# A change to a kernel

A Trainium2 kernel in raw Bass. Each change is traced through the code before it is run; then its result is given, and at the end why.

## The inputs

From the reference program:

~~~python
kernel_name = 'mk_decoder_postln_d1_seqx_r4_4b40fe'
~~~

The reference program's inputs, by name, type and shape:

~~~text
x: float32 [4, 1024, 256]
ctx_1024: float32 [4, 64, 256]
L0_attn_Wq: float32 [256, 256]
L0_attn_bq: float32 [256]
L0_attn_Wk: float32 [256, 256]
L0_attn_bk: float32 [256]
L0_attn_Wv: float32 [256, 256]
L0_attn_bv: float32 [256]
L0_attn_Wo: float32 [256, 256]
L0_attn_bo: float32 [256]
L0_xattn_Wq: float32 [256, 256]
L0_xattn_bq: float32 [256]
L0_xattn_Wkv: float32 [512, 256]
L0_xattn_bkv: float32 [512]
L0_xattn_Wo: float32 [256, 256]
L0_xattn_bo: float32 [256]
L0_ffn_ln1_w: float32 [256]
L0_ffn_ln1_b: float32 [256]
L0_ffn_w_qkv: float32 [256, 768]
L0_ffn_w_proj: float32 [256, 256]
L0_ffn_ln2_w: float32 [256]
L0_ffn_ln2_b: float32 [256]
L0_ffn_gate_w: float32 [256, 8]
L0_ffn_gate_b: float32 [8]
L0_ffn_w1: float32 [8, 256, 1024]
L0_ffn_w2: float32 [8, 1024, 256]
~~~

## The kernel

This version passes the check below. Parts that the changes do not touch are left out, as marked.

~~~python
from contextlib import ExitStack
import numpy as np
import concourse.bass as bass
from concourse import mybir
F32 = mybir.dt.float32
BF16 = mybir.dt.bfloat16
I32 = mybir.dt.int32
U32 = mybir.dt.uint32
ALU = mybir.AluOpType
ACT = mybir.ActivationFunctionType
AX = mybir.AxisListType
ds = bass.ds
B, S, D, H = 4, 1024, 256, 16
DK = D // H
P = 128
TPB = S // P
NT = B * TPB
# ... lines 18 to 23 left out
class Chain:
    def __init__(self, eng, sem, base=0):
        self.eng, self.sem, self.base, self.n = eng, sem, base, 0
    def link(self, ins):
        self.n += 1
        ins.then_inc(self.sem, 1)
        self.eng.wait_ge(self.sem, self.base + self.n)
def autocorrelation(nc, ctx, t, dram):
    def sb(name, shape, dt=F32):
        return ctx.enter_context(nc.sbuf_tensor("sb_" + name, shape, dt))
    def sem(name):
        return ctx.enter_context(nc.semaphore(name))
    X, ps = t["X"], t["ps"]
# ... lines 37 to 81 left out
    fold_steps, cross_steps, corr_steps, dve_steps, sort_steps = (sem("a_" + n) for n in (
# ... lines 83 to 85 left out
    with nc.Block() as block:
# ... lines 87 to 120 left out
        def _(pe):
# ... lines 122 to 134 left out
            def batch(b, last):
                pe.wait_ge(spectrum_T, 6 * (b + 1))
                for f in range(8):
                    r, q = f // 4, f % 4
                    if f < 4 and f % 2 == 0:
                        pe.wait_ge(corr_done, 2 + KT * b - 1 + f // 2)
                    elif f >= 4:
                        pe.wait_ge(qk_copied, 8 * b + f - 3)
                    for k in range(KT):
                        mm = pe.matmul(ps[4 + f % 4][:, :], xfT[:, k, r, q * P:(q + 1) * P], w_qk[:, k, :],
                                       start=(k == 0), stop=(k == KT - 1 and f != 3))
                    if f == 3:
                        mm = pe.matmul(ps[7][:, :], f0[:, :], b_qk[:, :], start=False, stop=True)
                    mm.then_inc(qk_done, 1)
                if not last:
                    forward(b + 1)
                pe.wait_ge(cross_done, b + 2)
                for c in range(KT):
                    cs = slice(c * P, (c + 1) * P)
                    for n, f in enumerate((0, 1, 4, 5)):
                        pe.matmul(ps[4 + 2 * c][:, :], cross[:, f, cs], inv_odd[:, n, :], start=(n == 0), stop=(n == 3))
                    for h in range(2):
                        for n in range(2):
                            mm = pe.matmul(ps[5 + 2 * c][:, h * 256:(h + 1) * 256], cross[:, 2 + h + 4 * n, cs],
                                           inv_even[:, 2 * h + n, :], start=(n == 0), stop=(n == 1))
                    mm.then_inc(inv_done, 1)
# ... lines 161 to 204 left out
        def _(act):
# ... lines 206 to 215 left out
            def batch(b, last):
                act.wait_ge(cross_done, b + 1)
                for f in range(8):
                    act.wait_ge(qk_done, 8 * b + f + 1)
                    act.activation(qk[:, f, :], ps[4 + f % 4][:, :], ACT.Identity).then_inc(qk_copied, 1)
                if not last:
                    turned(b + 1)
# ... lines 223 to 245 left out
        def _(dve):
# ... lines 247 to 255 left out
            def batch(b, last):
                if not last:
                    dve.wait_ge(spectrum, 4 * (b + 1))
                    folding(b + 1)
                dve.wait_ge(qk_copied, 8 * (b + 1))
                ch = Chain(dve, cross_steps, 4 * b)
                qr, kr, qi, ki = qk[:, 0:4, 0:D], qk[:, 0:4, D:2 * D], qk[:, 4:8, 0:D], qk[:, 4:8, D:2 * D]
                dve.tensor_tensor(cross[:, 4:8, :], qi, kr, ALU.mult)
                ch.link(dve.tensor_tensor(prod[:, :, :], qr, ki, ALU.mult))
                ch.link(dve.tensor_tensor(cross[:, 4:8, :], cross[:, 4:8, :], prod[:, :, :], ALU.subtract))
                dve.tensor_tensor(cross[:, 0:4, :], qr, kr, ALU.mult)
                ch.link(dve.tensor_tensor(prod[:, :, :], qi, ki, ALU.mult))
                ch.link(dve.tensor_tensor(cross[:, 0:4, :], cross[:, 0:4, :], prod[:, :, :], ALU.add))
                dve.tensor_copy(cross[0:1, 7, :], prod[0:1, 3, :])
                dve.tensor_tensor(cross[0:1, 3, :], qk[0:1, 3, 0:D], qk[0:1, 3, D:2 * D],
                                  ALU.mult).then_inc(cross_done, 1)
                ch = Chain(dve, corr_steps, 2 * KT * b)
                for c in range(KT):
                    dve.wait_ge(inv_done, KT * b + c + 1)
                    ch.link(dve.tensor_copy(prod[:, c, :], ps[5 + 2 * c][:, 256:512]))
                    dve.tensor_tensor(uv[:, c, 0, :], ps[5 + 2 * c][:, 0:256], prod[:, c, :], ALU.add)
                    ch.link(dve.tensor_tensor(uv[:, c, 1, :], prod[:, c, :], ps[5 + 2 * c][:, 0:256], ALU.subtract))
                    odd = ps[4 + 2 * c][:, :].rearrange("p (r n) -> p r n", r=2)
                    row = corr[:, ds(b * KT + c, 1), :].rearrange("p o (a r n) -> p (o a) r n", a=2, r=2)
                    dve.tensor_tensor(row[:, 0], uv[:, c, :, :], odd, ALU.add)
                    dve.tensor_tensor(row[:, 1], uv[:, c, :, :], odd, ALU.subtract).then_inc(corr_done, 1)
# ... lines 282 to 285 left out
            with dve.Fori(0, B - 1) as b:
                batch(b, False)
            batch(B - 1, True)
            ch = Chain(dve, dve_steps)
            dve.wait_ge(corr_done, 2 + G)
            for g in range(G):
                last = dve.max(m8[:, g, :], corr[:, g, :])
            ch.link(last)
            ch.link(dve.tensor_tensor(d8[:, :, :], m8[:, :, :], m8[:, :, 0:1].broadcast_to([P, G, TOP]), ALU.subtract))
            dve.sem_inc(diffs, 1)
            ch.link(dve.tensor_reduce(tail[:, 0:1], d8[:, :, TOP - 1], AX.X, ALU.max))
            dve.tensor_scalar(tail[:, 1:2], tail[:, 0:1], EXP_ZERO, None, ALU.is_ge).then_inc(tail_local, 1)
            dve.wait_ge(v_in, 80)
            for c in range(KT):
                dve.wait_ge(v_copied, c + 1)
                dve.tensor_tensor(
                    vblk[:, c, :, :].rearrange("p b (h i) -> p b h i", h=8),
                    vT[:, c, :].rearrange("p (b i) -> p b i", b=B).unsqueeze(2).broadcast_to([P, B, 8, DK]),
                    head_mask[:, :].unsqueeze(1).unsqueeze(3).broadcast_to([P, B, 8, DK]), ALU.mult).then_inc(vblk_done, 1)
# ... lines 305 to 307 left out
            ch.link(dve.tensor_reduce(wsum[:, :], e8[:, :, :], AX.X, ALU.add))
            ch.link(dve.reciprocal(wrec[:, :], wsum[:, :]))
            dve.wait_ge(zeroed, 2)
            ch.link(dve.tensor_tensor(w_sort[:, :, 0:TOP], e8[:, :, :],
                                      wrec[:, :].unsqueeze(2).broadcast_to([P, G, TOP]), ALU.mult))
# ... lines 313 to 315 left out
            with dve.If(general > 0):
                gs = Chain(dve, sort_steps)
                gs.link(dve.tensor_scalar(neg_m[:, :], m8[:, :, 0], -1.0, None, ALU.mult))
                STEPS = S // TOP
                for g in range(G):
                    with dve.Fori(0, STEPS) as i:
                        st = Chain(dve, sort_steps, 1 + g * STEPS * 2 + i * 2)
                        st.link(dve.max(cur8[:, :], corr[:, g, :]))
                        dve.tensor_copy(w_sort[:, g, ds(i * TOP, TOP)], cur8[:, :])
                        st.link(dve.match_replace(corr[:, g, :], cur8[:, :], corr[:, g, :], LOWEST))
                    dve.sem_inc(sorted_done, 1)
                for g in range(G):
                    dve.wait_ge(gen_exps, g + 1)
                    gs2 = Chain(dve, sort_steps, 1 + G * STEPS * 2 + g)
                    gs2.link(dve.reciprocal(wrec[:, g:g + 1], wsum[:, g:g + 1]))
                    dve.tensor_scalar(w_sort[:, g, :], w_sort[:, g, :], wrec[:, g:g + 1], None,
                                      ALU.mult).then_inc(gen_weights, 1)
                for b in range(B):
                    for i in range(1, TPB):
                        n = b * (TPB - 1) + i - 1
                        dve.wait_ge(gen_y, n + 1)
                        dve.tensor_tensor(X[:, b * TPB + i, :], X[:, b * TPB + i, :], ps[n % 4][:, 0:D],
                                          ALU.add).then_inc(gen_added, 1)
                dve.wait_ge(gen_added, B * (TPB - 1))
                dve.nop()
            dve.sem_inc(weights, 1)
            for b in range(B):
                dve.wait_ge(y_done, b + 1)
# ... lines 344 to 356 stand in the diff
def cross_attention(nc, ctx, t, dram):
    def sb(name, shape, dt=F32):
        return ctx.enter_context(nc.sbuf_tensor("sb_b_" + name, shape, dt))
    def sem(name):
        return ctx.enter_context(nc.semaphore("b_" + name))
    X, ps, pz, ident, neg_half = t["X"], t["ps"], t["pz"], t["ident"], t["neg_half"]
    C = dram["ctxT"].shape[1] // B
    HP = H // 2
# ... lines 365 to 375 left out
    ones_row = sb("ones_row", [1, P])
# ... lines 377 to 379 left out
    stats = sb("stats", [P, TPB, 6])
    mv = sb("mv", [P, TPB, 2])
    rstd = sb("rstd", [P, TPB])
    xs = sb("xs", [P, TPB, D])
# ... lines 384 to 391 left out
    w_in = sem("w_in")
    zeroed, k_done, k_copied, v_done = sem("zeroed"), sem("k_done"), sem("k_copied"), sem("v_done")
    kblk_done, vblk_done = sem("kblk_done"), sem("vblk_done")
    dve_steps = sem("dve_steps")
    spare = t["spare"]
    var_done, rstd_done, xs_done, xT_done, xT_copied, q_done, q_copied = (sem(n) for n in (
        "var_done", "rstd_done", "xs_done", "xT_done", "xT_copied", "q_done", "q_copied"))
    scores, shifted, probs, probsT, probsT_copied, pv, y_done, yT_done, yT_copied, out_done, res_done = (
        sem(n) for n in ("scores", "shifted", "probs", "probsT", "probsT_copied", "pv", "y_done", "yT_done",
                         "yT_copied", "out_done", "res_done"))
    loads = [
# ... lines 403 to 413 left out
    with nc.Block() as block:
# ... lines 415 to 504 left out
        def _(act):
# ... lines 506 to 516 left out
            with act.Fori(0, B) as b:
# ... lines 518 to 526 left out
                for s in range(TPB + 2):
# ... lines 528 to 540 left out
                    if s < TPB:
                        act.wait_ge(shifted, n0 + s + 1)
                        act.activation(pr[:, s % 2, :, :], pr[:, s % 2, :, :], ACT.Exp,
                                       scale=float(DK) ** -0.5).then_inc(probs, 1)
        @block.vector
        def _(dve):
# ... lines 547 to 555 left out
            LINKS = 3 + 2 * TPB
            with dve.Fori(0, B) as b:
                n0 = b * TPB
                ch = Chain(dve, dve_steps, b * LINKS)
                tiles = X[:, ds(n0, TPB), :]
# ... lines 561 to 563 left out
                for n in range(TPB):
                    tp = dve.tensor_scalar(xs[:, n, :], tiles[:, n, :], mv[:, n, 0:1], rstd[:, n:n + 1],
                                           ALU.subtract, ALU.mult)
                tp.then_inc(xs_done, 1)
                for s in range(TPB + 2):
                    u, v = s - 1, s - 2
                    if s < TPB:
# ... lines 571 to 575 left out
                        dve.tensor_tensor(pr[:, s % 2, :, :], sc,
                                          mx[:, s % 2, :].unsqueeze(2).broadcast_to([P, H, C]), ALU.subtract).then_inc(shifted, 1)
                    if 0 <= u < TPB:
                        dve.wait_ge(pv, n0 + u + 1)
                        o = ps[6][:, 0:H * (DK + 1)].rearrange("p (h d) -> p h d", h=H)
                        ch.link(dve.reciprocal(rec[:, u % 2, :], o[:, :, DK]))
                        if u >= 2:
                            dve.wait_ge(yT_done, n0 + u - 1)
                        dve.tensor_tensor(y[:, u % 2, :].rearrange("p (h d) -> p h d", h=H), o[:, :, 0:DK],
                                          rec[:, u % 2, :].unsqueeze(2).broadcast_to([P, H, DK]), ALU.mult).then_inc(y_done, 1)
                    if 0 <= v < TPB:
                        dve.wait_ge(out_done, n0 + v + 1)
                        dve.tensor_tensor(tiles[:, v, :], xs[:, v, :], ps[7][:, D:2 * D], ALU.add).then_inc(res_done, 1)
                dve.wait_ge(res_done, 1 + n0 + TPB)
            assert ch.n == LINKS, ch.n
def project_qkv(nc, ctx, t, dram):
    def sb(name, shape, dt=F32):
        return ctx.enter_context(nc.sbuf_tensor("sb_c_" + name, shape, dt))
    def sem(name):
        return ctx.enter_context(nc.semaphore("c_" + name))
    X, ps, pz, ident, neg_half, v_all = t["X"], t["ps"], t["pz"], t["ident"], t["neg_half"], t["v_all"]
# ... lines 597 to 599 left out
    stats = sb("stats", [P, TPB, 6])
    mv = sb("mv", [P, TPB, 2])
    rstd = sb("rstd", [P, TPB])
    xs = sb("xs", [P, TPB, D])
    xT = sb("xT", [P, KT, S])
    parts = sb("parts", [P, 2, 3, S], BF16)
    rest = sb("rest", [P, 2, S])
    w_in, dve_steps = sem("w_in"), sem("dve_steps")
    spare = t["spare"]
    var_done, rstd_done, xs_done, xT_done, xT_copied = (sem(n) for n in (
        "var_done", "rstd_done", "xs_done", "xT_done", "xT_copied"))
    qk_done, high_done, rest_done, mid_done, low_done = (sem(n) for n in (
        "qk_done", "high_done", "rest_done", "mid_done", "low_done"))
    stored = [sem("stored0"), sem("stored1")]
    v_done, v_copied = sem("v_done"), sem("v_copied")
    U = 2 * KT
    loads = [(w[:, :, :], dram["w_qkv"].rearrange("(k p) n -> p k n", p=P)),
             (ln_w[:, :], dram["ln1_w"]), (ln_b[:, :], dram["ln1_b"])]
    with nc.Block() as block:
        @block.sync
        def _(sp):
            for q in stored:
                sp.sem_inc(q, 16)
            for dst, src in loads:
                sp.dma_start(dst, src).then_inc(w_in, 16)
            with sp.Fori(0, B) as b:
                for u in range(U):
                    dst = (dram["q_parts"], dram["k_parts"])[u // KT]
                    sp.wait_ge(high_done, U * b + u + 1)
                    sp.wait_ge(mid_done, U * b + u + 1)
                    sp.wait_ge(low_done, U * b + u + 1)
                    for i in range(3):
                        sp.dma_start(dst[i, ds(b * D + (u % KT) * P, P), :], parts[:, u % 2, i, :]).then_inc(stored[u % 2], 16)
            for q in stored:
# ... lines 634 to 651 stand in the diff
            with pe.Fori(0, B) as b:
                pe.wait_ge(xs_done, 2 * (b + 1))
                pe.wait_ge(v_copied, 1 + TPB // 2 * b)
                for n in range(TPB):
                    for k in range(KT):
                        tr = pe.transpose(ps[2 * (n // 4) + k][:, n % 4 * P:(n % 4 + 1) * P],
                                          xs[:, n, k * P:(k + 1) * P], ident[:, :])
                    if n % 4 == 3:
                        tr.then_inc(xT_done, 1)
                pe.wait_ge(xT_copied, 4 * (b + 1))
                for u in range(U):
                    if u >= 2:
                        pe.wait_ge(rest_done, 1 + U * b + u - 1)
                    else:
                        pe.wait_ge(rest_done, 1 + U * b)
# ... lines 667 to 670 left out
                    mm.then_inc(qk_done, 1)
                for n in range(TPB // 2):
                    for r in range(2):
                        i = 2 * n + r
                        for k in range(KT):
                            mm = pe.matmul(ps[n][:, r * D:(r + 1) * D], xT[:, k, i * P:(i + 1) * P],
                                           w[:, k, 2 * D:3 * D], start=(k == 0), stop=(k == KT - 1))
                    mm.then_inc(v_done, 1)
        @block.scalar
# ... lines 680 to 685 stand in the diff
                    for k in range(KT):
                        act.activation(xT[:, k, h * 512:(h + 1) * 512], ps[2 * h + k][:, :], ACT.Identity,
                                       bias=ln_b[:, k:k + 1], scale=ln_w[:, k:k + 1]).then_inc(xT_copied, 1)
                for u in range(U):
                    act.wait_ge(qk_done, U * b + u + 1)
# ... lines 691 to 696 stand in the diff
                                   ps[n][:, :].rearrange("p (r h d) -> p h r d", r=2, h=H), ACT.Identity).then_inc(v_copied, 1)
# ... lines 698 to 716 stand in the diff
                        dve.wait_ge(low_done, U * b + u - 1)
                    dve.scalar_tensor_tensor(out=rest[:, u % 2, :],
# ... lines 719 to 726 stand in the diff
    def sem(name):
        return ctx.enter_context(nc.semaphore("m_" + name))
    ps, ident, v_all, y_all = t["ps"], t["ident"], t["v_all"], t["y_all"]
    HEADS = B * H
    R = 6 * DK
    NB = 4
    q_s = sb("q", [R + 3, NB, S], BF16)
    k_s = sb("k", [R + 3, NB, S], BF16)
    v_s = sb("v", [P, 2, TPB, 32])
    pT = sb("pT", [P, 4, S])
    mx2 = sb("mx2", [P, 2, TPB, 2])
    neg_mx = sb("neg_mx", [P, 2, TPB])
    mxT = sb("mxT", [TPB, P])
    mx_rest = sb("mx_rest", [TPB, P])
    mx_parts = sb("mx_parts", [TPB, 2, 3, P], BF16)
    y_raw = sb("y_raw", [P, 256])
    rec = sb("rec", [P, 8])
    q_in = [sem(f"qk_in{i}") for i in range(NB)]
    max_in = [sem(f"max_in{i}") for i in range(NB)]
# ... lines 746 to 753 stand in the diff
            body(s, s, s // NB, 0)
        with eng.Fori(1, HEADS // NB) as it:
            for q in range(NB):
                body(it * NB + q, q, it, None)
        for s in range(HEADS, HEADS + 3):
            body(s, s % NB, s // NB, HEADS)
    def has(s, lag, edge):
        return edge is None or 0 <= s - lag < HEADS
    def turn(par, it, lag):
        return (par - lag) % NB, it + 1 - (1 if par < lag else 0)
    with nc.Block() as block:
        @block.sync
        def _(sp):
            def load(g, i):
                for dst, src, rows in ((q_s, "q_parts", ((0, 3), (0, 2), (0, 1))), (k_s, "k_parts", (0, 1, 2))):
                    at = 0
                    for n, r in zip((3, 2, 1), rows):
                        for j in range(n):
                            part = (r[0] + j) if src == "q_parts" else r
                            sp.dma_start(dst[at:at + DK, i, :], dram[src][part, ds(g * DK, DK), :]).then_inc(q_in[i], 16)
                            at += DK
            load(0, 0)
            def slot(s, par, it, edge):
                if has(s, -1, edge):
                    if not (edge == 0 and s + 1 < NB):
                        sp.wait_ge(scores2, 2 * TPB * (s + 2 - NB))
                    load(s + 1, (par + 1) % NB)
                if has(s, 1, edge):
                    i, _ = turn(par, it, 1)
                    sp.wait_ge(split_done, s)
                    for r in range(3):
                        sp.dma_start(q_s[R + r:R + r + 1, i, :].rearrange("o (t n) -> o t n", t=TPB),
                                     mx_parts[:, (par - 1) % 2, r, :]).then_inc(max_in[i], 16)
            for s in range(NB):
                slot(s, s, 0, 0)
            with sp.Fori(1, HEADS // NB - 1) as it:
                for q in range(NB):
                    slot(it * NB + q, q, it, None)
# ... lines 792 to 794 left out
        def _(pool):
            pool.memset(v_s[:, :, :, DK + 1:32], 0.0).then_inc(set_up, 1)
            pool.memset(v_s[:, :, :, DK:DK + 1], 1.0).then_inc(set_up, 1)
            pool.wait_ge(set_up, 3)
            def slot(s, par, it, edge):
                if has(s, 2, edge):
                    if not (edge == 0 and s - 4 < 0):
                        pool.wait_ge(pv, TPB * (s - 3))
# ... lines 803 to 808 stand in the diff
            pe.wait_ge(set_up, 3)
            def free_bank(read, g, par, j, edge):
                n = 2 * TPB * par + j
                if n == 0:
                    need = 2 * TPB * g
                elif n < 3:
                    need = 0
                else:
                    need = 2 * TPB * g + j - 2
                if not isinstance(need, int) or need > 0:
                    pe.wait_ge(read, need)
                return n % 3
            def sums(e, par2, m, edge_first):
                if m == 0 and not edge_first:
                    pe.wait_ge(y_copied, e)
                pe.wait_ge(exped, 2 * TPB * e + 2 * (m + 1))
# ... lines 825 to 828 left out
                mm.then_inc(pv, 1)
            def slot(s, par, it, edge):
                one, two, three = has(s, 0, edge), has(s, 2, edge), has(s, 3, edge)
                if one:
                    i, use = turn(par, it, 0)
                    pe.wait_ge(q_in[i], 12 * 16 * use)
                if two:
                    i2, use2 = turn(par, it, 2)
                for k in range(TPB):
                    if one:
                        for h in range(2):
                            j = 2 * k + h
                            bank = free_bank(maxed, s, par, j, edge)
                            pe.matmul(ps[bank][:, :], q_s[0:R, i, k * P:(k + 1) * P],
                                      k_s[0:R, i, h * 512:(h + 1) * 512], start=True, stop=True).then_inc(scores1, 1)
                    if two:
                        e = s - 2
                        if k == 0:
                            pe.wait_ge(max_in[i2], 48 * use2)
                            pe.wait_ge(v_in, e + 1)
                        for h in range(2):
                            j = 2 * k + h
                            bank = 3 + free_bank(exped, e, par, j, edge)
                            mm = pe.matmul(ps[bank][:, :], k_s[:, i2, k * P:(k + 1) * P],
                                           q_s[:, i2, h * 512:(h + 1) * 512], start=True, stop=True)
                            mm.then_inc(scores2, 1)
                    if k < 2:
                        if three:
                            sums(s - 3, (par - 3) % 2, TPB - 2 + k, False)
                    elif two:
                        sums(s - 2, par % 2, k - 2, edge == 0 and s == 2)
                    if k == 1 and has(s, 1, edge):
                        pe.wait_ge(neg_done, s)
                        if not (edge == 0 and s < 4):
                            pe.wait_ge(y_stored, s - 3)
                        pe.transpose(ps[7][0:TPB, 0:P], neg_mx[:, (par - 1) % 2, :], ident[:, :]).then_inc(mxT_done, 1)
                    if k == 4 and three:
                        pe.wait_ge(y_copied, s - 2)
                        if has(s, 1, edge):
                            pe.wait_ge(mxT_read, s)
                        else:
                            pe.wait_ge(y_stored, s - 3)
                        for r in range(2):
                            tr = pe.transpose(ps[7][:, r * P:(r + 1) * P], y_raw[:, r * P:(r + 1) * P], ident[:, :])
                        tr.then_inc(yT_done, 1)
            slots(pe, slot)
        @block.scalar
        def _(act):
            def slot(s, par, it, edge):
                two, three = has(s, 2, edge), has(s, 3, edge)
                for k in range(TPB):
                    if two:
                        e = s - 2
                        for h in range(2):
                            j = 2 * k + h
                            act.wait_ge(scores2, 2 * TPB * e + j + 1)
                            if h == 0 and not (edge == 0 and s == 2 and k < 4):
# ... lines 886 to 891 stand in the diff
                            act.wait_ge(yT_done, s - 3)
                        act.activation(y_raw[:, :], ps[6][:, 0:256], ACT.Identity).then_inc(y_copied, 1)
            slots(act, slot)
        @block.vector
        def _(dve):
# ... lines 897 to 934 stand in the diff
        return ctx.enter_context(nc.sbuf_tensor("sb_g_" + name, shape, dt))
    def sem(name):
        return ctx.enter_context(nc.semaphore("g_" + name))
    X, Z, ps, pz, ident, neg_half, y_all, logits = (t[n] for n in (
        "X", "Z", "ps", "pz", "ident", "neg_half", "y_all", "logits"))
    E = dram["gate_w"].shape[1]
    w = sb("w", [P, KT, D])
    w_gate = sb("w_gate", [P, KT, E])
    b_gate = sb("b_gate", [1, E])
    ln_w = sb("ln_w", [P, KT])
    ln_b = sb("ln_b", [P, KT])
    ones_row = sb("ones_row", [1, P])
    zeros = sb("zeros", [P, D])
    stats = sb("stats", [P, TPB, 6])
    mv = sb("mv", [P, TPB, 2])
    rstd = sb("rstd", [P, TPB])
# ... lines 951 to 953 left out
    zs = sb("zs", [P, TPB, D])
    zT = sb("zT", [P, KT, S])
    w_in, dve_steps, ready, cleared = sem("w_in"), sem("dve_steps"), sem("ready"), sem("cleared")
    ys_done, yT_done, yT_copied, out_done, res_done = (sem(n) for n in (
        "ys_done", "yT_done", "yT_copied", "out_done", "res_done"))
    spare, x3_added = t["spare"], sem("x3_added")
    var_done, rstd_done, zs_done, z_kept, zT_done, zT_copied, logits_done, logits_copied = (sem(n) for n in (
        "var_done", "rstd_done", "zs_done", "z_kept", "zT_done", "zT_copied", "logits_done", "logits_copied"))
    loads = [(w[:, :, :], dram["w_proj"].rearrange("(k p) n -> p k n", p=P)),
             (w_gate[:, :, :], dram["gate_w"].rearrange("(k p) n -> p k n", p=P)),
             (b_gate[:, :], dram["gate_b"]), (ln_w[:, :], dram["ln2_w"]), (ln_b[:, :], dram["ln2_b"])]
    with nc.Block() as block:
        @block.sync
        def _(sp):
            for dst, src in loads:
                sp.dma_start(dst, src).then_inc(w_in, 16)
            sp.wait_ge(ready, 2)
            sp.dma_start(dram["sorted"].rearrange("(j p) d -> p j d", p=P),
                         zeros[:, :].unsqueeze(1).broadcast_to([P, dram["sorted"].shape[0] // P, D])).then_inc(cleared, 16)
# ... lines 973 to 998 stand in the diff
                    for k in range(KT):
                        tr = pe.transpose(ps[2 * (n // 4) + k][:, n % 4 * P:(n % 4 + 1) * P],
                                          ys[:, n, k * P:(k + 1) * P], ident[:, :])
                    if n % 4 == 3:
                        tr.then_inc(yT_done, 1)
# ... lines 1004 to 1014 stand in the diff
                        tr = pe.transpose(ps[2 * (n // 4) + k][:, n % 4 * P:(n % 4 + 1) * P],
                                          zs[:, n, k * P:(k + 1) * P], ident[:, :])
                    if n % 4 == 3:
# ... lines 1018 to 1066 stand in the diff
    def sem(name):
        return ctx.enter_context(nc.semaphore("r_" + name))
    ps, logits, dest, owner, Z = (t[n] for n in ("ps", "logits", "dest", "owner", "Z"))
    E = dram["gate_w"].shape[1]
    J = dram["sorted"].shape[0] // P
    before = sb("before", [P, P])
    every = sb("every", [P, P])
    prefer = sb("prefer", [P, E])
    starts = sb("starts", [P, NT])
# ... lines 1076 to 1090 left out
    w_in, ones_set, hot_done, counted, steps, dest_done, scattered = (sem(n) for n in (
        "w_in", "ones_set", "hot_done", "counted", "steps", "dest_done", "scattered"))
    loads = [(before[:, :], dram["before"]), (prefer[:, :], dram["prefer"]), (starts[:, :], dram["starts"]),
             (block_no[:, :], dram["block_no"])]
    with nc.Block() as block:
        @block.sync
        def _(sp):
            for dst, src in loads:
                sp.dma_start(dst, src).then_inc(w_in, 16)
        @block.gpsimd
        def _(pool):
            pool.memset(every[:, :], 1.0).then_inc(ones_set, 1)
            pool.wait_ge(dest_done, 1)
            for n in range(NT):
                pool.indirect_dma_start(dram["sorted"], bass.IndirectOffsetOnAxis(ap=dest[:, n:n + 1], axis=0),
                                        Z[:, n, :], None).then_inc(scattered, 16)
            pool.wait_ge(scattered, 16 * NT)
        @block.tensor
        def _(pe):
            pe.wait_ge(w_in, 16 * len(loads))
# ... lines 1111 to 1116 left out
        def _(dve):
            dve.wait_ge(w_in, 16 * len(loads))
            ch = Chain(dve, steps)
            def over_e(ap):
                return ap.unsqueeze(2).broadcast_to([P, NT, E])
            ch.link(dve.tensor_reduce(best[:, :], logits[:, :, :], AX.X, ALU.max))
            ch.link(dve.tensor_tensor(hot[:, :, :], logits[:, :, :], over_e(best[:, :]), ALU.is_equal))
# ... lines 1124 to 1153 left out
def experts(nc, ctx, t, dram):
    def sb(name, shape, dt=F32):
        return ctx.enter_context(nc.sbuf_tensor("sb_e_" + name, shape, dt))
    def sem(name):
        return ctx.enter_context(nc.semaphore("e_" + name))
    ps, pz, ident, owner = (t[n] for n in ("ps", "pz", "ident", "owner"))
    E, _, HID = dram["w1"].shape
    HT = HID // P
    J = dram["sorted"].shape[0] // P
    W = 3
# ... lines 1164 to 1175 left out
    stored = [sem(f"stored{i}") for i in range(W)]
    xT_done, xT_copied, h_done, h_copied, y_done, y_copied = (sem(n) for n in (
# ... lines 1178 to 1180 left out
    with nc.Block() as block:
# ... lines 1182 to 1212 left out
        def _(pe):
            def turn(j, it, q):
                pe.wait_ge(rows_in[q], 16 * (it + 1))
                pe.wait_ge(xT_copied, 2 * j)
                for k in range(KT):
                    tr = pe.transpose(ps[7][:, k * P:(k + 1) * P], x_in[:, q, k * P:(k + 1) * P], ident[:, :])
                tr.then_inc(xT_done, 1)
# ... lines 1220 to 1286 left out
def finish(nc, ctx, t, dram, out):
    def sb(name, shape, dt=F32):
        return ctx.enter_context(nc.sbuf_tensor("sb_f_" + name, shape, dt))
    def sem(name):
        return ctx.enter_context(nc.semaphore("f_" + name))
    X, dest, Y, neg_half = (t[n] for n in ("X", "dest", "Z", "neg_half"))
    stats = sb("stats", [P, TPB, 6])
    mv = sb("mv", [P, TPB, 2])
    rstd = sb("rstd", [P, TPB])
    gathered = [sem(f"gathered{b}") for b in range(B)]
    spare = t["spare"]
    summed, dve_steps, var_done, rstd_done, normed, stored = (sem(n) for n in (
        "summed", "dve_steps", "var_done", "rstd_done", "normed", "stored"))
    with nc.Block() as block:
# ... lines 1301 to 1312 left out
        def _(dve):
            ch = Chain(dve, dve_steps)
            for b in range(B):
                dve.wait_ge(gathered[b], 16 * TPB)
                tiles = X[:, b * TPB:(b + 1) * TPB, :]
# ... lines 1318 to 1321 left out
                for n in range(TPB):
                    tp = dve.tensor_scalar(tiles[:, n, :], tiles[:, n, :], mv[:, n, 0:1], rstd[:, n:n + 1],
# ... lines 1324 to 1331 left out
def decoder(nc, dram, out):
    E = dram["gate_w"].shape[1]
# ... lines 1334 to 1338 left out
    with ExitStack() as ctx:
        def sb(name, shape, dt=F32):
            return ctx.enter_context(nc.sbuf_tensor(name, shape, dt))
        t = {}
        pz = ctx.enter_context(nc.psum_tensor("banks", [P, 8, 512], F32))
        t["pz"], t["ps"] = pz, [pz[:, i, :] for i in range(8)]
        t["X"] = sb("X", [P, NT, D])
        t["ident"] = sb("ident_sb", [P, P])
        t["neg_half"] = sb("neg_half", [P, TPB])
        t["spare"] = ctx.enter_context(nc.semaphore("spare"))
# ... lines 1349 to 1360 left out
        with ExitStack() as attention:
            t["y_all"] = attention.enter_context(nc.sbuf_tensor("y_all", [P, B * H, TPB, DK], F32))
            with ExitStack() as own:
                t["v_all"] = own.enter_context(nc.sbuf_tensor("v_all", [P, B * H, TPB, DK], F32))
# ... lines 1365 to 1368 left out
            t["Z"] = attention.enter_context(nc.sbuf_tensor("Z", [P, NT, D], F32))
            t["logits"] = attention.enter_context(nc.sbuf_tensor("logits", [P, NT, E], F32))
            t["dest"] = attention.enter_context(nc.sbuf_tensor("dest", [P, NT], U32))
            t["owner"] = attention.enter_context(nc.sbuf_tensor("owner", [1, J], I32))
# ... lines 1373 to 1395 left out
def kernel(**inputs):
# ... lines 1397 to 1403 left out
    E = f["L0_ffn_gate_w"].shape[1]
# ... lines 1405 to 1442 left out
~~~

## The check

Each version is built for the chip and then run in the instruction-level simulator with its race detector on. The run must end, and the outputs must be finite and agree with the reference within bounds. A version can fail by a data race, a semaphore race, a deadlock, NaN or inf, wrong values, a read of memory that it has not written, or a refusal by the build. The simulator fills memory that was never written with NaN and refuses most reads of bytes that still belong to an earlier tile. The race detector takes semaphore waits and drains, with what follows from them, as order. Queue order serves between TensorE's matmuls and transposes, except in the row-tile case below; on another engine it does not order a compute instruction's write after an earlier compute instruction's read, whatever the distance. It also counts as data races, when nothing orders them, two engines on one PSUM bank and 32-partition quadrant, reads included; two matmuls from different row tiles of one tiling mode into one bank and quadrant; and two Pool instructions in which different Q7 cores both read or both write the same 16 partitions, the cores being counted from each operand's start partition. A wait on an engine's compute instruction covers its earlier compute instructions. Most reads of SBUF or PSUM bytes last written under another tensor's name are refused, padding included.

## Change 1, to the kernel above

~~~diff
--- before.py
+++ after.py
@@ -344,13 +344,13 @@
                 dve.tensor_tensor(X[:, b * TPB, :], X[:, b * TPB, :], ps[4 + b][:, 0:D], ALU.add)
 def alone(eng, spare):
     eng.sem_inc(spare, 1)
-def layer_stats(dve, ch, tiles, stats, mv, spare):
+def layer_stats(dve, ch, tiles, stats, mv, spare, count=TPB):
     alone(dve, spare)
-    for n in range(TPB):
+    for n in range(count):
         last = dve.bn_stats(stats[:, n, :], tiles[:, n, :])
     ch.link(last)
     alone(dve, spare)
-    for n in range(TPB):
+    for n in range(count):
         last = dve.bn_aggr(mv[:, n, :], stats[:, n, :])
     ch.link(last)
     ch.link(dve.tensor_scalar(mv[:, :, 1], mv[:, :, 1], EPS, None, ALU.add))
@@ -634,18 +634,21 @@
                 sp.wait_ge(q, 16 + 3 * 16 * B * U // 2)
         @block.gpsimd
         def _(pool):
-            with pool.Fori(0, B) as b:
-                for r in range(2):
-                    pool.wait_ge(var_done, 2 * b + r + 1)
-                    pool.tensor_tensor(rstd[:, :], mv[:, :, 1], neg_half[:, :], ALU.pow).then_inc(rstd_done, 1)
+            def scale(b, r):
+                pool.wait_ge(var_done, 2 * b + r + 1)
+                pool.tensor_tensor(rstd[:, :], mv[:, :, 1], neg_half[:, :], ALU.pow).then_inc(rstd_done, 1)
+            def units(b, last):
                 for u in range(U):
-                    pool.wait_ge(rest_done, 1 + U * b + u + 1)
-                    pool.wait_ge(stored[u % 2], 16 + 48 * (U // 2 * b + u // 2))
-                    alone(pool, spare)
-                    pool.tensor_copy(parts[:, u % 2, 1, :], rest[:, u % 2, :]).then_inc(mid_done, 1)
+                    if u % 2 == 0 and not last:
+                        scale(b + 1, u // 2)
                     pool.wait_ge(mid_done, U * b + u + 1)
                     pool.tensor_tensor(parts[:, u % 2, 2, :], rest[:, u % 2, :], parts[:, u % 2, 1, :],
                                        ALU.subtract).then_inc(low_done, 1)
+            scale(0, 0)
+            scale(0, 1)
+            with pool.Fori(0, B - 1) as b:
+                units(b, False)
+            units(B - 1, True)
         @block.tensor
         def _(pe):
             pe.wait_ge(w_in, 16 * len(loads))
@@ -680,6 +683,9 @@
         def _(act):
             act.sem_inc(v_copied, 1)
             act.wait_ge(w_in, 16 * len(loads))
+            def middle(b, u):
+                act.wait_ge(rest_done, 1 + U * b + u + 1)
+                act.activation(parts[:, u % 2, 1, :], rest[:, u % 2, :], ACT.Identity).then_inc(mid_done, 1)
             with act.Fori(0, B) as b:
                 for h in range(2):
                     act.wait_ge(xT_done, 2 * b + h + 1)
@@ -691,6 +697,9 @@
                     act.wait_ge(stored[u % 2], 16 + 48 * (U // 2 * b + u // 2))
                     act.activation(parts[:, u % 2, 0, :], pz[:, 4 + 2 * (u % 2):6 + 2 * (u % 2), :].rearrange("p q n -> p (q n)"),
                                    ACT.Identity, scale=float(DK) ** -0.5 if u < KT else 1.0).then_inc(high_done, 1)
+                    if u >= 1:
+                        middle(b, u - 1)
+                middle(b, U - 1)
                 for n in range(TPB // 2):
                     act.wait_ge(v_done, TPB // 2 * b + n + 1)
                     act.activation(v_all[:, ds(b * H, H), 2 * n:2 * n + 2, :],
@@ -698,19 +707,18 @@
         @block.vector
         def _(dve):
             dve.sem_inc(rest_done, 1)
-            LINKS = 6
-            with dve.Fori(0, B) as b:
-                ch = Chain(dve, dve_steps, b * LINKS)
+            def norm(b, r):
+                ch = Chain(dve, dve_steps, 6 * b + 3 * r)
                 tiles = X[:, ds(b * TPB, TPB), :]
-                for r in range(2):
-                    layer_stats(dve, ch, tiles, stats, mv, spare)
-                    dve.sem_inc(var_done, 1)
-                    dve.wait_ge(rstd_done, 2 * b + r + 1)
-                    for n in range(TPB):
-                        tp = dve.tensor_scalar((tiles, xs)[r][:, n, :], tiles[:, n, :], mv[:, n, 0:1], rstd[:, n:n + 1],
-                                               ALU.subtract, ALU.mult)
-                    tp.then_inc(xs_done, 1)
-                    dve.wait_ge(xs_done, 2 * b + r + 1)
+                layer_stats(dve, ch, tiles, stats, mv, spare)
+                dve.sem_inc(var_done, 1)
+                dve.wait_ge(rstd_done, 2 * b + r + 1)
+                for n in range(TPB):
+                    tp = dve.tensor_scalar((tiles, xs)[r][:, n, :], tiles[:, n, :], mv[:, n, 0:1], rstd[:, n:n + 1],
+                                           ALU.subtract, ALU.mult)
+                tp.then_inc(xs_done, 1)
+                dve.wait_ge(xs_done, 2 * b + r + 1)
+            def units(b, last):
                 for u in range(U):
                     dve.wait_ge(high_done, U * b + u + 1)
                     if u >= 2:
@@ -719,8 +727,14 @@
                                              in0=pz[:, 4 + 2 * (u % 2):6 + 2 * (u % 2), :].rearrange("p q n -> p (q n)"),
                                              scalar=float(DK) ** -0.5 if u < KT else 1.0, in1=parts[:, u % 2, 0, :],
                                              op0=ALU.mult, op1=ALU.subtract).then_inc(rest_done, 1)
+                    if u % 2 == 0 and not last:
+                        norm(b + 1, u // 2)
                 dve.wait_ge(low_done, U * (b + 1))
-            assert ch.n == LINKS, ch.n
+            norm(0, 0)
+            norm(0, 1)
+            with dve.Fori(0, B - 1) as b:
+                units(b, False)
+            units(B - 1, True)
 def self_attention(nc, ctx, t, dram):
     def sb(name, shape, dt=F32):
         return ctx.enter_context(nc.sbuf_tensor("sb_m_" + name, shape, dt))
@@ -746,8 +760,8 @@
     set_up, v_in, scores1, maxed, neg_done, mxT_done, mxT_read, split_done = (sem(n) for n in (
         "set_up", "v_in", "scores1", "maxed", "neg_done", "mxT_done", "mxT_read", "split_done"))
     y_rec, spare = sem("y_rec"), t["spare"]
-    scores2, exped, pv, y_copied, yT_done, y_stored, dve_steps = (sem(n) for n in (
-        "scores2", "exped", "pv", "y_copied", "yT_done", "y_stored", "dve_steps"))
+    scores2, exped, pv, y_copied, yT_done, y_stored, pool_steps = (sem(n) for n in (
+        "scores2", "exped", "pv", "y_copied", "yT_done", "y_stored", "pool_steps"))
     LINKS1 = 3
     def slots(eng, body):
         for s in range(NB):
@@ -803,6 +817,19 @@
                     alone(pool, spare)
                     pool.tensor_copy(v_s[:, par % 2, :, 0:DK],
                                      v_all[:, ds(s - 2, 1), :, :].rearrange("p o n d -> p (o n) d")).then_inc(v_in, 1)
+                if has(s, 1, edge):
+                    c = Chain(pool, pool_steps, (s - 1) * LINKS1)
+                    mp = mx_parts[:, (par - 1) % 2, :, :]
+                    i, use = turn(par, it, 3)
+                    if not (edge == 0 and s < 3):
+                        pool.wait_ge(max_in[i], 48 * use)
+                    pool.wait_ge(mxT_read, s)
+                    alone(pool, spare)
+                    c.link(pool.tensor_copy(mp[:, 0, :], mxT[:, :]))
+                    c.link(pool.tensor_tensor(mx_rest[:, :], mxT[:, :], mp[:, 0, :], ALU.subtract))
+                    alone(pool, spare)
+                    c.link(pool.tensor_copy(mp[:, 1, :], mx_rest[:, :]))
+                    pool.tensor_tensor(mp[:, 2, :], mx_rest[:, :], mp[:, 1, :], ALU.subtract).then_inc(split_done, 1)
             slots(pool, slot)
         @block.tensor
         def _(pe):
@@ -886,6 +913,11 @@
                                 act.wait_ge(pv, TPB * e + k - 3)
                             act.activation(pT[:, k % 4, h * 512:(h + 1) * 512], ps[3 + (2 * TPB * par + j) % 3][:, :],
                                            ACT.Exp).then_inc(exped, 1)
+                    if k == 2 and has(s, 1, edge):
+                        act.wait_ge(mxT_done, s)
+                        if not (edge == 0 and s < 2):
+                            act.wait_ge(split_done, s - 1)
+                        act.activation(mxT[:, :], ps[7][0:TPB, 0:P], ACT.Identity).then_inc(mxT_read, 1)
                     if k == 1 and three:
                         act.wait_ge(pv, TPB * (s - 2))
                         if not (edge == 0 and s == 3):
@@ -897,38 +929,25 @@
             dve.memset(k_s[R:R + 3, :, :], 1.0).then_inc(set_up, 1)
             def slot(s, par, it, edge):
                 one, three = has(s, 0, edge), has(s, 3, edge)
-                for k in range(TPB):
+                for j in range(2 * TPB):
                     if one:
-                        for h in range(2):
-                            j = 2 * k + h
-                            dve.wait_ge(scores1, 2 * TPB * s + j + 1)
-                            dve.tensor_reduce(mx2[:, par % 2, k, h:h + 1], ps[(2 * TPB * par + j) % 3][:, :], AX.X, ALU.max).then_inc(maxed, 1)
-                    if k == 1 and has(s, 1, edge):
-                        c = Chain(dve, dve_steps, (s - 1) * LINKS1)
-                        mp = mx_parts[:, (par - 1) % 2, :, :]
-                        i, use = turn(par, it, 3)
-                        dve.wait_ge(mxT_done, s)
-                        dve.tensor_copy(mxT[:, :], ps[7][0:TPB, 0:P]).then_inc(mxT_read, 1)
-                        if not (edge == 0 and s < 3):
-                            dve.wait_ge(max_in[i], 48 * use)
-                        dve.wait_ge(mxT_read, s)
-                        c.link(dve.tensor_copy(mp[:, 0, :], mxT[:, :]))
-                        c.link(dve.tensor_tensor(mx_rest[:, :], mxT[:, :], mp[:, 0, :], ALU.subtract))
-                        c.link(dve.tensor_copy(mp[:, 1, :], mx_rest[:, :]))
-                        dve.tensor_tensor(mp[:, 2, :], mx_rest[:, :], mp[:, 1, :], ALU.subtract).then_inc(split_done, 1)
-                    if k == 4 and three:
+                        dve.wait_ge(scores1, 2 * TPB * s + j + 1)
+                        dve.tensor_reduce(mx2[:, par % 2, j // 2, j % 2:j % 2 + 1], ps[(2 * TPB * par + j) % 3][:, :],
+                                          AX.X, ALU.max).then_inc(maxed, 1)
+                    if j == 0 and has(s, 1, edge):
+                        dve.wait_ge(maxed, 2 * TPB * s)
+                        dve.tensor_reduce(neg_mx[:, (par - 1) % 2, :], mx2[:, (par - 1) % 2, :, :], AX.X, ALU.max,
+                                          negate=True).then_inc(neg_done, 1)
+                    yt = ps[7][:, 0:256].rearrange("p (r j d) -> p j r d", r=2, j=4)
+                    if j == 10 and three:
                         dve.wait_ge(yT_done, s - 2)
-                        yt = ps[7][:, 0:256].rearrange("p (r j d) -> p j r d", r=2, j=4)
                         dve.reciprocal(rec[:, :].rearrange("p (j r) -> p j r", j=4), yt[:, :, :, DK]).then_inc(y_rec, 1)
+                    if j == 11 and three:
                         dve.wait_ge(y_rec, s - 2)
                         dve.tensor_tensor(
                             y_all[:, ds(s - 3, 1), :, :].rearrange("p o (j r) d -> p (o j) r d", j=4), yt[:, :, :, 0:DK],
                             rec[:, :].rearrange("p (j r) -> p j r", j=4).unsqueeze(3).broadcast_to([P, 4, 2, DK]),
                             ALU.mult).then_inc(y_stored, 1)
-                if one:
-                    dve.wait_ge(maxed, 2 * TPB * (s + 1))
-                    dve.tensor_reduce(neg_mx[:, par % 2, :], mx2[:, par % 2, :, :], AX.X, ALU.max,
-                                      negate=True).then_inc(neg_done, 1)
             slots(dve, slot)
 def gate(nc, ctx, t, dram):
     def sb(name, shape, dt=F32):
@@ -973,26 +992,33 @@
             sp.wait_ge(cleared, 16)
         @block.gpsimd
         def _(pool):
-            pool.sem_inc(z_kept, 1)
             pool.memset(ones_row[:, :], 1.0).then_inc(ready, 1)
             pool.memset(zeros[:, :], 0.0).then_inc(ready, 1)
             pool.wait_ge(ready, 2)
-            with pool.Fori(0, B) as b:
+            pool.sem_inc(x3_added, 1)
+            def gather_heads(b):
                 pool.wait_ge(yT_done, 1 + 2 * b)
                 alone(pool, spare)
                 pool.tensor_copy(ys[:, :, :].rearrange("p n (h d) -> p h n d", h=H), y_all[:, ds(b * H, H), :, :]).then_inc(ys_done, 1)
+            def batch(b, more):
                 pool.wait_ge(var_done, b + 1)
                 pool.tensor_tensor(rstd[:, :], mv[:, :, 1], neg_half[:, :], ALU.pow).then_inc(rstd_done, 1)
+                if more:
+                    gather_heads(b + 2)
                 pool.wait_ge(zs_done, b + 1)
                 alone(pool, spare)
-                pool.tensor_copy(Z[:, ds(b * TPB, TPB), :], zs[:, :, :]).then_inc(z_kept, 1)
                 pool.tensor_tensor(X[:, ds(b * TPB, TPB), :], X[:, ds(b * TPB, TPB), :], x3[:, :, :], ALU.add).then_inc(x3_added, 1)
+            gather_heads(0)
+            gather_heads(1)
+            with pool.Fori(0, B - 2) as b:
+                batch(b, True)
+            batch(B - 2, False)
+            batch(B - 1, False)
         @block.tensor
         def _(pe):
             pe.sem_inc(yT_done, 1)
-            pe.wait_ge(w_in, 16 * len(loads))
-            pe.wait_ge(ready, 2)
-            with pe.Fori(0, B) as b:
+            pe.sem_inc(zT_done, 1)
+            def project(b):
                 pe.wait_ge(ys_done, b + 1)
                 pe.wait_ge(zT_copied, 1 + 4 * b)
                 for n in range(TPB):
@@ -1004,11 +1030,14 @@
                 pe.wait_ge(yT_copied, 2 * (b + 1))
                 pe.wait_ge(logits_copied, 1 + b)
                 for n in range(TPB):
+                    if n == 0:
+                        pe.wait_ge(res_done, 1 + TPB // 2 * b)
                     for k in range(KT):
                         mm = pe.matmul(ps[4 + n // 2][:, n % 2 * D:(n % 2 + 1) * D], yT[:, k, n * P:(n + 1) * P],
                                        w[:, k, :], start=(k == 0), stop=(k == KT - 1))
                     if n % 2 == 1:
                         mm.then_inc(out_done, 1)
+            def score(b):
                 pe.wait_ge(zs_done, b + 1)
                 for n in range(TPB):
                     for k in range(KT):
@@ -1018,49 +1047,66 @@
                         tr.then_inc(zT_done, 1)
                 pe.wait_ge(zT_copied, 1 + 4 * (b + 1))
                 for n in range(TPB):
-                    pe.matmul(ps[4][:, n * E:(n + 1) * E], ones_row[:, :], b_gate[:, :], start=True, stop=False)
+                    pe.matmul(ps[0][:, n * E:(n + 1) * E], ones_row[:, :], b_gate[:, :], start=True, stop=False)
                     for k in range(KT):
-                        mm = pe.matmul(ps[4][:, n * E:(n + 1) * E], zT[:, k, n * P:(n + 1) * P], w_gate[:, k, :],
+                        mm = pe.matmul(ps[0][:, n * E:(n + 1) * E], zT[:, k, n * P:(n + 1) * P], w_gate[:, k, :],
                                        start=False, stop=(k == KT - 1))
                 mm.then_inc(logits_done, 1)
+            pe.wait_ge(w_in, 16 * len(loads))
+            pe.wait_ge(ready, 2)
+            project(0)
+            with pe.Fori(0, B - 1) as b:
+                project(b + 1)
+                score(b)
+            score(B - 1)
         @block.scalar
         def _(act):
-            act.sem_inc(logits_copied, 1)
-            act.sem_inc(zT_copied, 1)
-            act.wait_ge(w_in, 16 * len(loads))
-            with act.Fori(0, B) as b:
+            def first(b):
                 for h in range(2):
                     act.wait_ge(yT_done, 1 + 2 * b + h + 1)
                     act.activation(yT[:, :, h * 512:(h + 1) * 512], pz[:, 2 * h:2 * h + 2, :], ACT.Identity).then_inc(yT_copied, 1)
+            def second(b):
+                act.wait_ge(zs_done, b + 1)
+                act.activation(Z[:, ds(b * TPB, TPB), :], zs[:, :, :], ACT.Identity).then_inc(z_kept, 1)
                 for h in range(2):
-                    act.wait_ge(zT_done, 2 * b + h + 1)
+                    act.wait_ge(zT_done, 1 + 2 * b + h + 1)
                     for k in range(KT):
                         act.activation(zT[:, k, h * 512:(h + 1) * 512], ps[2 * h + k][:, :], ACT.Identity,
                                        bias=ln_b[:, k:k + 1], scale=ln_w[:, k:k + 1]).then_inc(zT_copied, 1)
                 act.wait_ge(logits_done, b + 1)
-                act.activation(logits[:, ds(b * TPB, TPB), :], ps[4][:, 0:TPB * E].rearrange("p (n e) -> p n e", n=TPB),
+                act.activation(logits[:, ds(b * TPB, TPB), :], ps[0][:, 0:TPB * E].rearrange("p (n e) -> p n e", n=TPB),
                                ACT.Identity).then_inc(logits_copied, 1)
+            act.wait_ge(w_in, 16 * len(loads))
+            act.sem_inc(zT_copied, 1)
+            act.sem_inc(logits_copied, 1)
+            act.sem_inc(z_kept, 1)
+            first(0)
+            with act.Fori(0, B - 1) as b:
+                first(b + 1)
+                second(b)
+            second(B - 1)
         @block.vector
         def _(dve):
-            LINKS = 3
+            dve.sem_inc(res_done, 1)
             with dve.Fori(0, B) as b:
-                ch = Chain(dve, dve_steps, b * LINKS)
+                ch = Chain(dve, dve_steps, b * 3)
                 tiles = X[:, ds(b * TPB, TPB), :]
                 for n in range(TPB // 2):
                     dve.wait_ge(out_done, TPB // 2 * b + n + 1)
+                    if n == 0:
+                        dve.wait_ge(x3_added, 1 + b)
                     dve.tensor_tensor(x3[:, 2 * n:2 * n + 2, :], tiles[:, 2 * n:2 * n + 2, :],
                                       ps[4 + n][:, :].rearrange("p (r d) -> p r d", r=2), ALU.add).then_inc(res_done, 1)
-                dve.wait_ge(res_done, TPB // 2 * (b + 1))
+                dve.wait_ge(res_done, 1 + TPB // 2 * (b + 1))
                 layer_stats(dve, ch, x3, stats, mv, spare)
                 dve.sem_inc(var_done, 1)
                 dve.wait_ge(rstd_done, b + 1)
                 dve.wait_ge(z_kept, 1 + b)
+                dve.wait_ge(zT_done, 1 + 2 * b)
                 for n in range(TPB):
                     tp = dve.tensor_scalar(zs[:, n, :], x3[:, n, :], mv[:, n, 0:1], rstd[:, n:n + 1],
                                            ALU.subtract, ALU.mult)
                 tp.then_inc(zs_done, 1)
-                dve.wait_ge(x3_added, b + 1)
-            assert ch.n == LINKS, ch.n
 def route(nc, ctx, t, dram):
     def sb(name, shape, dt=F32):
         return ctx.enter_context(nc.sbuf_tensor("sb_r_" + name, shape, dt))
~~~

### Trace

1. Inventory of the diff.
   - `layer_stats` gains `count=TPB`.
   - `project_qkv`, pool: rstd work moves to `scale`. The middle-part copy and its `rest_done`/`stored` waits leave, and `units` is peeled.
   - `project_qkv`, act: `middle` writes `parts[.,1]` and increments `mid_done`.
   - `project_qkv`, dve: `norm(b+1, r)` runs between units.
   - `self_attention`: `dve_steps` becomes `pool_steps`. Act copies bank 7 to `mxT`, pool splits it into `mx_parts`, and dve moves `neg_mx` to the next slot's j=0 and the y work to j=10 and 11.
   - `gate`, pool: `gather_heads` runs ahead, `x3_added` gets an initial 1, and the `Z` copy leaves.
   - `gate`, pe: split into `project` and `score`, logits move to `ps[0]`, and `zT_done` gets an initial 1.
   - `gate`, act: split into `first` and `second`, and it writes `Z`.
   - `gate`, dve: `res_done` gets an initial 1, with new waits on `x3_added` and `zT_done`.

2. `layer_stats`: no call passes `count`, so the default 8 keeps the old loops. It still makes three links, which fits `Chain(dve, dve_steps, 6 * b + 3 * r)`: bases 0, 3, 6, 9.

3. qkv, may act overwrite `parts[.,1]` while a store reads it? U = 4. The act order is high(0), high(1), mid(0), high(2), mid(1), high(3), mid(2), mid(3). high(2) waits `stored[0]` for unit 0, and mid(2) comes later on the same queue. Pool's low(2) waits `mid_done`, which follows that same wait. `rest[0]` is rewritten at u=2 after `low_done` U*b+1, and low(0) itself waited for mid(0), so both readers are finished. Ordered.

4. qkv, can the interleave lock? In batch 0, dve does rest(0), then norm(1,0), which increments `var_done` to 3. Pool's `scale(1, 0)` waits for 3 before low(0), and dve waits `rstd_done` 3. rest(2) needs `low_done` 1, supplied after that scale. norm(1,1) at u=2 gives `var_done` 4, and pool reaches it after low(1), which needs mid(1), issued after high(2). high(2) needs `stored[0]`, hence low(0). Progress holds. `xs` is rewritten by norm(1,1) after `high_done` 3. That follows `qk_done` 3 and so the batch 0 transposes, since PE work completes in program order. The last trip, `units(3, True)`, has no norm or scale on either side.

5. Self-attention, `mxT`: act at slot s waits `mxT_done` s and, from s=2, `split_done` s-1, so the pool reads of the former head are over. Pool waits `mxT_read` s. Its rewrite of `mx_rest` after the previous slot's last read is ordered through act's `split_done` wait. `mx_parts` of parity s-1 was read by head s-3's DMAs, and `max_in[i] >= 48 * use` covers them.

6. Bank 7 now has act and dve readers. PE's transpose at k=1 waits `y_stored` s-3, act reads, PE at k=4 waits `mxT_read` s, and dve waits `yT_done` s-2. No pair overlaps. Pool never touches PSUM; act and dve may.

7. `mx2` and `neg_mx`: at s=2, j=0, dve writes `mx2[0]`, last read by the neg reduce in slot 1. PE in slot 1 waited `neg_done` 1 before its later matmuls, and dve waits `scores1` 33, so the write follows the read. PE at k=1 needs `neg_done` s, and dve's j=0 needs only `scores1` 16s+1, issued at k=0. No cycle. At s=HEADS, dve skips the score wait and waits `maxed` 16*HEADS, which is reached.

8. Gate, start values. Act gives `zT_copied` 1, `logits_copied` 1 and `z_kept` 1. PE gives `yT_done` 1 and `zT_done` 1. Pool gives `x3_added` 1, dve gives `res_done` 1. PE runs `project(0)`: `ys_done` 1 is met, `pe.wait_ge(zT_copied, 1 + 4 * b)` asks 1 and is met, `logits_copied` asks 1 and is met, `res_done` asks 1 and is met. Batch 0 is projected.

9. Do the waits inside `project`, written for the old order, suit the new one? The loop is `project(b + 1)` then `score(b)`. At b=0, `project(1)` asks `ys_done` 2: `gather_heads(1)` waits `yT_done` 3, reached by project(0), so it is met. Next, `pe.wait_ge(zT_copied, 1 + 4 * b)` with b=1 asks for 5. The start value is 1. The only other increments are the four in act's `second(0)` (2 halves by KT=2).

10. Can `second(0)` supply them? Act does `first(0)`, then in its loop `first(1)` before `second(0)`. `first(1)` waits `yT_done >= 1 + 2 + 0 + 1 = 4`, which only the transposes of `project(1)` raise beyond 3, and those stand behind the wait for 5. Even apart from that, `second(0)` waits `zT_done >= 2`. The start value gives 1, and the rest comes from `score(0)`, placed after `project(1)` on PE. So PE waits for act and act waits for PE. The value stays at 1.

11. A second closed loop sits in the same function: `pe.wait_ge(logits_copied, 1 + b)` asks 2 in `project(1)`, while `logits_copied` reaches 2 only after `logits_done` 1 from `score(0)`. Gate's PE and act bodies are printed whole for these waits. The omitted gate lines 951 to 953 lie among the allocations and hold no engine code.

12. The other engines cannot release it. Dve finishes batch 0 with `zs_done` 1 (`z_kept` 1, `zT_done` 1, `x3_added` 1 all met), then waits `out_done` 5. Pool in `batch(0, True)` waits `yT_done` 5 in `gather_heads(2)`. All four stop.

13. Weighing: the two earlier phases show no unordered pair in the printed lines, and the gate cycle holds on every schedule, independent of timing. The forecast is a hang in gate, at PE's `zT_copied` wait for 5 in `project(1)`.

Verdict before the run: it deadlocks (chance of passing: 2 in 100).

### Result

The version deadlocked.

~~~text
DeadlockException: Deadlock detected!
simulate(): machine quiescent with 38 timeline(s) still parked — deadlock:
  core 0 I-5205: parked on SemWait { wait: SyncWait { sync_type: semaphore, id: 214, ant_name: Some("g_yT_done"), wait_mode: sem_ge_reg, wait_value: None, wait_reg: Some("Pool_tmp_5202") }, receive_overhead_ns: 8 }
  core 0 I-5296: parked on SemWait { wait: SyncWait { sync_type: semaphore, id: 224, ant_name: Some("g_zT_copied"), wait_mode: sem_ge_reg, wait_value: None, wait_reg: Some("PE_tmp_5293") }, receive_overhead_ns: 29 }
~~~

## Trying a fix

Steps 9 to 11 found this fault. Of the 38 parked timelines two are printed: PE on `g_zT_copied`, and Pool on `g_yT_done`, the consequence in step 12. The repair must wait only for `score(b - 1)` before `project(b + 1)`, and guard `ps[0]`'s logits before the transposes.

~~~diff
--- before.py
+++ after.py
@@ -1021,5 +1021,4 @@
             def project(b):
                 pe.wait_ge(ys_done, b + 1)
-                pe.wait_ge(zT_copied, 1 + 4 * b)
                 for n in range(TPB):
                     for k in range(KT):
@@ -1029,5 +1028,4 @@
                         tr.then_inc(yT_done, 1)
                 pe.wait_ge(yT_copied, 2 * (b + 1))
-                pe.wait_ge(logits_copied, 1 + b)
                 for n in range(TPB):
                     if n == 0:
@@ -1057,4 +1055,5 @@
             project(0)
             with pe.Fori(0, B - 1) as b:
+                pe.wait_ge(logits_copied, 1 + b)
                 project(b + 1)
                 score(b)
~~~

At b=0 the wait asks for the start value 1; at b=1 it asks for 2, supplied by `second(0)`. It now precedes the transposes that overwrite the logits in `ps[0]`, and `score` itself has already waited for the `zT` copies. `project(0)` needs neither wait. The remaining risk is a race hidden by the hang; the printed waits on `zs`, `x3`, `ys` and the banks show none, so passing is likely. Chance of passing: 88 in 100.

The patched version failed with a data race.

~~~text
PsumBankConflict: PSUM bank conflict (core 0): Activation READ(banks) and the earlier PE WRITE(banks) both use PSUM bank 0, partitions 0-31, and nothing orders them: the earlier instruction is PE instruction #5800 and engine Activation is only synchronized with PE instructions through #5793. Two engines may not access one 2048-byte PSUM bank within the same 32-partition quadrant at the same time, reads included and whether or not their bytes overlap (here partitions 0-127 on PE and 0-127 on Activation): the bank is one single-ported RAM per partition and the hardware does not arbitrate. On trn2 the NEFF runs to completion and NRT reports TRAINIUM_NC_ERROR_TYPE_PSUM_COLLISION (NRT_EXEC_COMPLETED_WITH_ERR, code 1004), a colliding read can return corrupted data and a colliding Activation or DVE write is mostly dropped; measured for every pairing of a PE write, an Activation read or write and a DVE read or write in one block, clean across quadrants and across banks. Order the two with a semaphore wait, or put them on different banks. (neuron-cc's scheduler fences such pairs, in a pass co
~~~

### A second try, on top of the first

The deadlock is gone; the first patch fell short at the tail. Activation reads bank 0 and is synchronized with PE only through #5793, while PE #5800 wrote that bank; the message is cut at its end. In gate, `score(2)` in the last trip ends with logits in `ps[0]`, which act reads after `logits_done` 3. `score(B - 1)` follows with no `project`, so with no wait on `logits_copied`, and its transposes overwrite `ps[0]` after only `zs_done` 4. That pair likely is the one named. The logits' move to `ps[0]` set it off: `ps[4]` was not a transpose target. In the trips, the wait before `project(b + 1)` guards this. The tail needs it too, for the start value 1 plus batches 0 to 2: `logits_copied` 4, which is B.

~~~diff
--- before.py
+++ after.py
@@ -1058,4 +1058,5 @@
                 project(b + 1)
                 score(b)
+            pe.wait_ge(logits_copied, B)
             score(B - 1)
         @block.scalar
~~~

Act's `second(2)` raises `logits_copied` to 4 without needing `score(3)`, so the wait ends, and the transposes then follow the logits read. The fifth increment needs `logits_done` 4, which comes after the wait. Act, pool and dve tails keep their own printed waits. The numbers in the message fit a transpose shortly after the last logits matmul, though the phase is inferred; a different hidden race is the residual risk. Chance of passing: 90 in 100.

The patched version passed the check.

The run confirms that the waits on `logits_copied` before `project(b + 1)` and `score(B - 1)` leave no hang or race in the check; the patched version was not run on a chip. With the two old waits gone from `project`, they cure both faults and take back nothing of the change: bank 0 needs that order. The two patched versions differ in the tail line alone, so that line removed the race. The first forecast's "the banks show none" was wrong: the logits read in `ps[0]` was unguarded at the tail.

## Why change 1 failed

Two rules decide the case. The first comes from the code: an engine's queue is in order, so a wait cannot be met by work that depends on instructions behind it. Before the change, batch b-1 was scored ahead of the projection of batch b, so both kept waits were reached.

The second is the Trainium skill's PSUM page: two engines may not access one bank and quadrant at once. Before the change the logits lay in `ps[4]`, which no transpose wrote, and the `logits_copied` wait stood before the next batch's matmuls into it. In the peeled tail of change 1 no projection, and so no such wait, stands between `score(2)` and `score(3)`. The hang hid this.

On a chip. The cycle would hang there too, since no engine can supply the increment. With the cycle gone, the tail could raise a `PSUM_COLLISION`, and the logits of batch 2 could be read wrong.

The trace in hindsight. Steps 9 and 10 decided the deadlock. Step 11's second cycle is real as well, and the patched version removes it by moving the wait out of `project(b + 1)`, where it asked for 2 + b, to the loop, where it asks for 1 + b. The trace did not look at `score(3)`, which follows `score(2)` with the logits still to be read from `ps[0]`. That race was already in change 1.

Four side statements are inexact. Step 9, "The only other increments are the four in act's `second(0)`": every `second(b)` adds four; those four are the ones needed for 5. Step 6, "PE's transpose at k=1 waits `y_stored` s-3": skipped for s below 4; at s = 1 the phase has no earlier read of bank 7, and at s = 2 and 3 the `max_in` wait at k=0 orders the transpose after act's read. Its "PE at k=4 waits `mxT_read` s" holds only up to s = HEADS; in the last two slots PE waits `y_stored` s-3 instead. Step 7, "needs only `scores1` 16s+1": the negated reduce also waits `maxed` 16s, supplied by dve itself.

The passing run agrees with steps 2 to 7.

To carry over. When a loop is pipelined so that one stage of batch b+1 is issued before another stage of batch b, recompute each wait kept in the advanced stage at its first pipelined trip, and check that its increments do not depend on work queued behind it. Then check the peeled tail: a stage that relied on a wait in the other stage has lost it where that stage is absent.
